# A change to a kernel

A Trainium2 kernel in raw Bass. Each change is traced through the code before it is run; then its result is given, and at the end why.

## The inputs

From the reference program:

~~~python
kernel_name = 'mk_flamingo_gated_d1_seqx_r4_5b3756'
~~~

The reference program's inputs, by name, type and shape:

~~~text
x: float32 [8, 256, 1024]
ctx_4096: float32 [8, 256, 1024]
g_xattn: float32 [1]
g_ffn: float32 [1]
L0_ffn_gate_w: float32 [2752, 1024]
L0_ffn_up_w: float32 [2752, 1024]
L0_ffn_down_w: float32 [1024, 2752]
L0_ffn_gate_w_scale: float32 []
L0_ffn_up_w_scale: float32 []
L0_ffn_down_w_scale: float32 []
L0_ffn_gate_in_scale: float32 []
L0_ffn_up_in_scale: float32 []
L0_ffn_down_in_scale: float32 []
~~~

## The kernel

This version passes the check below.

~~~python
from contextlib import ExitStack
import concourse.bass as bass
from concourse import mybir
P = 128
BATCH, SEQ, DIM, INNER = 8, 256, 1024, 2752
TT = SEQ // P
KD = DIM // P
HALVES = DIM // 512
PAIRS = -(-INNER // 256)
KI = 2 * PAIRS
TAIL = INNER - (PAIRS - 1) * 256
DTAIL = INNER - (KI - 1) * P
FULL = PAIRS - 1
EPS = 1e-5
FP8_MAX = 448.0
MIN_NORMAL = 2.0 ** -6
ROUND = 2.0 ** 20
SCORE_SCALE = float(SEQ) ** -0.5
WARM = (56, 20, 150)
def gated_xattn_ffn(nc, x, ctx, ctx_t, scalars, gate_main, gate_tail, up_main, up_tail,
                    down_main, down_tail, out):
    f32, bf16, u16 = mybir.dt.float32, mybir.dt.bfloat16, mybir.dt.uint16
    ALU, ACT, AX = mybir.AluOpType, mybir.ActivationFunctionType, mybir.AxisListType
    es = ExitStack()
    with es:
        def sb(name, shape, dt):
            return es.enter_context(nc.sbuf_tensor(name, shape, dt))
        def ps(name):
            return es.enter_context(nc.psum_tensor(name, [P, 512], f32))
        def sem(name):
            return es.enter_context(nc.semaphore(name))
        w_gate = sb("w_gate", [P, PAIRS, KD, 256], bf16)
        w_up = sb("w_up", [P, PAIRS, KD, 256], bf16)
        w_down = sb("w_down", [P, KI, DIM], bf16)
        hq = sb("hq", [P, KI, SEQ], bf16)
        qT = sb("qT", [P, 2, KD, SEQ], bf16)
        xs = [sb(f"x_row{i}", [P, TT, DIM], f32) for i in range(2)]
        ctx_sb = sb("ctx_sb", [P, TT, DIM], f32)
        ctxT = sb("ctxT", [P, KD, SEQ], f32)
        lnT = sb("lnT", [P, KD, SEQ], f32)
        z = lnT[:, :, :].rearrange("p (s a) n -> p s (a n)", s=2)
        qrow = sb("qrow", [P, 2, DIM], bf16)
        stage = qrow[:, :, :].rearrange("p a n -> p (a n)").bitcast(f32).rearrange("p (s n) -> p s n", s=2)
        probs = stage[:, 1, :].rearrange("p (t c) -> p t c", t=TT)
        zmag = sb("zmag", [P, 2, DIM], bf16)
        act_sb = sb("act_sb", [P, 2, 512], f32)
        hmag = sb("hmag", [P, 2, 512], bf16)
        ident = sb("ident", [P, P], f32)
        ident_b = sb("ident_b", [P, P], bf16)
        sc = sb("sc", [P, 8], f32)
        fac = sb("fac", [P, 8], f32)
        stats = sb("stats", [P, TT, HALVES, 6], f32)
        mv = sb("mv", [P, TT, 2], f32)
        veps = sb("veps", [P, TT], f32)
        rstd = sb("rstd", [P, TT], f32)
        nhalf = sb("nhalf", [P, TT], f32)
        nm = sb("nm", [P, TT], f32)
        rs2 = sb("rs2", [P, TT, 2], f32)
        nm2 = sb("nm2", [P, TT, 2], f32)
        rs2r = sb("rs2r", [P, TT, 2], f32)
        nm2r = sb("nm2r", [P, TT, 2], f32)
        mx = sb("mx", [P, TT], f32)
        nmx = sb("nmx", [P, TT], f32)
        den = sb("den", [P, TT], f32)
        rden = sb("rden", [P, TT], f32)
        ps_gate = [ps("ps_gate0"), ps("ps_gate1")]
        ps_up = [ps("ps_up0"), ps("ps_up1")]
        ps_down = [ps("ps_down0"), ps("ps_down1")]
        ps_misc = [ps("ps_misc0"), ps("ps_misc1")]
        s_scal = sem("scalars_loaded")
        s_x = [[sem(f"x_loaded{i}_{t}") for t in range(TT)] for i in range(2)]
        s_ctx = sem("ctx_loaded")
        s_ctxt = sem("ctxT_loaded")
        s_wgu = [sem(f"gate_up_weights{p}") for p in range(PAIRS)]
        s_wd = [sem(f"down_weights{h}") for h in range(2)]
        s_store = [sem(f"out_stored{t}") for t in range(TT)]
        s_pad = sem("padding_zeroed")
        s_ident = sem("identity_zeroed")
        s_const = sem("constants_ready")
        s_tanh = sem("tanh_ready")
        s_fac = sem("factors_ready")
        s_var = sem("variance_ready")
        s_rstd = sem("rstd_ready")
        s_nm1 = sem("norm1_ready")
        s_staged = sem("ln_staged")
        s_lnx = sem("ln_transposed")
        s_lne = sem("lnT_written")
        s_score = sem("scores_done")
        s_max = sem("max_ready")
        s_exp = sem("exp_done")
        s_prob = sem("probs_ready")
        s_att = sem("attended")
        s_x1 = sem("x1_ready")
        s_nm2 = sem("norm2_ready")
        s_zmag = sem("scaled_z_ready")
        s_z = sem("z_ready")
        s_q = sem("q_ready")
        s_qx = sem("q_transposed")
        s_qe = sem("qT_written")
        s_gate = sem("gate_done")
        s_up = sem("up_done")
        s_silu = sem("silu_done")
        s_h = sem("hidden_made")
        s_hq = sem("hidden_quantised")
        s_down = sem("down_done")
        s_out = sem("out_ready")
        s_dve = sem("dve_chain")
        NG = TT * HALVES
        NJ = 2 * TT
        def first(b):
            return isinstance(b, int) and b == 0
        block = es.enter_context(nc.Block())
        @block.sync
        def _(sp):
            sp.dma_start(sc[:, :], scalars.to_broadcast([P, 8])).then_inc(s_scal, 16)
            def load_x(a, t, odd):
                sp.dma_start(xs[odd][:, t, :], x[bass.ds(a, 1), t * P:(t + 1) * P, :].rearrange("o p n -> p (o n)"))\
                    .then_inc(s_x[odd][t], 16)
            def load_ctxt(a):
                sp.dma_start(ctxT[:, :, :], ctx_t[bass.ds(a, 1), :, :, :].rearrange("o p k n -> p (o k) n"))\
                    .then_inc(s_ctxt, 16)
            def load_ctx(a):
                sp.dma_start(ctx_sb[:, :, :], ctx[bass.ds(a, 1), :, :].rearrange("o (t p) n -> p (o t) n", p=P))\
                    .then_inc(s_ctx, 16)
            def store(b, t, odd):
                sp.wait_ge(s_out, NG * b + HALVES * (t + 1))
                sp.dma_start(out[bass.ds(b, 1), t * P:(t + 1) * P, :].rearrange("o p n -> p (o n)"), xs[odd][:, t, :])\
                    .then_inc(s_store[t], 16)
            def row(b, odd, following):
                if following:
                    sp.wait_ge(s_score, TT * b + 2 * TT)
                    load_ctxt(b + 2)
                    sp.wait_ge(s_att, NG * b + 2 * NG)
                    load_ctx(b + 2)
                for t in range(TT):
                    store(b, t, odd)
                    if following:
                        sp.wait_ge(s_store[t], 16 * b + 16)
                        load_x(b + 2, t, odd)
            for t in range(TT):
                load_x(0, t, 0)
            load_ctxt(0)
            load_ctx(0)
            for t in range(TT):
                load_x(1, t, 1)
            sp.wait_ge(s_score, TT)
            load_ctxt(1)
            sp.wait_ge(s_att, NG)
            load_ctx(1)
            with sp.Fori(0, BATCH - 3, 2) as b:
                row(b, 0, True)
                row(b + 1, 1, True)
            row(BATCH - 2, 0, False)
            row(BATCH - 1, 1, False)
            for t in range(TT):
                sp.wait_ge(s_store[t], 16 * BATCH)
        @block.gpsimd
        def _(pool):
            pool.memset(w_down[DTAIL:P, KI - 1, :], 0.0).then_inc(s_pad, 1)
            pool.wait_ge(s_pad, 1)
            pool.memset(nhalf[:, :], -0.5).then_inc(s_const, 1)
            pool.memset(ident[:, :], 0.0).then_inc(s_ident, 1)
            pool.memset(ident_b[:, :], 0.0).then_inc(s_ident, 1)
            pool.wait_ge(s_const, 1)
            pool.wait_ge(s_ident, 2)
            for m in (ident, ident_b):
                pool.affine_select(out=m[:, :], in_=m[:, :], compare_op=ALU.not_equal, fill=1.0,
                                   base=0, pattern=[[-1, P]], channel_multiplier=1).then_inc(s_const, 1)
            def inverse_root(n, t):
                pool.wait_ge(s_var, n + 1)
                pool.tensor_tensor(rstd[:, t:t + 1], veps[:, t:t + 1], nhalf[:, t:t + 1], ALU.pow)\
                    .then_inc(s_rstd, 1)
            def load_pair(p):
                pool.dma_start(w_gate[:, p, :, :], gate_main[:, p, :, :]).then_inc(s_wgu[p], 16)
                pool.dma_start(w_up[:, p, :, :], up_main[:, p, :, :]).then_inc(s_wgu[p], 16)
            load_pair(0)
            load_pair(1)
            for t in range(TT):
                inverse_root(t, t)
            for p in range(2, FULL):
                load_pair(p)
            pool.dma_start(w_gate[:, FULL, :, 0:TAIL], gate_tail).then_inc(s_wgu[FULL], 16)
            pool.dma_start(w_up[:, FULL, :, 0:TAIL], up_tail).then_inc(s_wgu[FULL], 16)
            for t in range(TT):
                inverse_root(TT + t, t)
            half = KI // 2
            pool.dma_start(w_down[:, 0:half, :], down_main[:, 0:half, :]).then_inc(s_wd[0], 16)
            pool.dma_start(w_down[:, half:KI - 1, :], down_main[:, half:KI - 1, :]).then_inc(s_wd[1], 16)
            pool.dma_start(w_down[0:DTAIL, KI - 1, :], down_tail).then_inc(s_wd[1], 16)
            with pool.Fori(1, BATCH) as a:
                for n in range(2 * TT):
                    inverse_root(2 * TT * a + n, n % TT)
        @block.scalar
        def _(act):
            act.wait_ge(s_scal, 16)
            act.activation(fac[:, 0:2], sc[:, 0:2], ACT.Tanh).then_inc(s_tanh, 1)
            def ln_stage(a, i, odd):
                t, h = divmod(i, HALVES)
                if h == 0:
                    act.wait_ge(s_nm1, TT * a + t + 1)
                if i >= 2:
                    act.wait_ge(s_lnx, NG * a + i - 1)
                act.activation(stage[:, i % 2, :], xs[odd][:, t, h * 512:(h + 1) * 512], ACT.Identity,
                               bias=nm[:, t:t + 1], scale=rstd[:, t:t + 1]).then_inc(s_staged, 1)
            def ln_evac(a, i):
                t, h = divmod(i, HALVES)
                act.wait_ge(s_lnx, NG * a + i + 1)
                act.activation(lnT[:, 4 * h:4 * h + 4, t * P:(t + 1) * P],
                               ps_misc[i % 2][:, :].rearrange("p (k n) -> p k n", n=P), ACT.Copy)\
                    .then_inc(s_lne, 1)
            def exps(a):
                for t in range(TT):
                    act.wait_ge(s_max, TT * a + t + 1)
                    act.activation(probs[:, t, :], ps_misc[t][:, 0:SEQ], ACT.Exp, bias=nmx[:, t:t + 1],
                                   scale=SCORE_SCALE, accum_out=den[:, t:t + 1]).then_inc(s_exp, 1)
            def make_z(a, j, odd):
                w, t = divmod(j, TT)
                if w == 0:
                    act.wait_ge(s_nm2, TT * a + t + 1)
                if j >= 2:
                    act.wait_ge(s_q, NJ * a + j - 1)
                act.activation(zmag[:, j % 2, :], xs[odd][:, t, :], ACT.Identity,
                               bias=nm2r[:, t, w:w + 1], scale=rs2r[:, t, w:w + 1]).then_inc(s_zmag, 1)
                act.activation(z[:, j % 2, :], xs[odd][:, t, :], ACT.Identity,
                               bias=nm2[:, t, w:w + 1], scale=rs2[:, t, w:w + 1]).then_inc(s_z, 1)
            def q_evac(a, j):
                w, t = divmod(j, TT)
                act.wait_ge(s_qx, NJ * a + j + 1)
                act.activation(qT[:, w, :, t * P:(t + 1) * P],
                               ps_misc[(j + 1) % 2][:, :].bitcast(bf16).rearrange("p (k n) -> p k n", n=P), ACT.Copy)\
                    .then_inc(s_qe, 1)
            def silu(b, p):
                act.wait_ge(s_gate, PAIRS * b + p + 1)
                if p >= 2 or not first(b):
                    act.wait_ge(s_hq, PAIRS * b + p - 1)
                if p < FULL:
                    act.activation(act_sb[:, p % 2, :], ps_gate[p % 2][:, :], ACT.Silu,
                                   scale=fac[:, 2:3]).then_inc(s_silu, 1)
                else:
                    act.activation(act_sb[:, p % 2, 0:SEQ], ps_gate[p % 2][:, 0:SEQ], ACT.Silu, scale=fac[:, 2:3])
                    act.activation(act_sb[0:DTAIL, p % 2, SEQ:2 * SEQ], ps_gate[p % 2][0:DTAIL, SEQ:2 * SEQ],
                                   ACT.Silu, scale=fac[0:DTAIL, 2:3]).then_inc(s_silu, 1)
            for i in range(NG):
                ln_stage(0, i, 0)
            exps(0)
            make_z(0, 0, 0)
            make_z(0, 1, 0)
            make_z(0, 2, 0)
            q_evac(0, 0)
            q_evac(0, 1)
            make_z(0, 3, 0)
            act.wait_ge(s_fac, 1)
            def row(b, odd, following):
                a = b + 1
                for p in range(PAIRS):
                    if following:
                        if p == 1:
                            ln_stage(a, 0, 1 - odd)
                            ln_stage(a, 1, 1 - odd)
                        if p == 2:
                            ln_evac(a, 0)
                            ln_evac(a, 1)
                        if p == 3:
                            ln_stage(a, 2, 1 - odd)
                            ln_stage(a, 3, 1 - odd)
                        if p == 4:
                            ln_evac(a, 2)
                            ln_evac(a, 3)
                        if p == 5:
                            exps(a)
                        if p == 8:
                            make_z(a, 0, 1 - odd)
                        if p == 9:
                            make_z(a, 1, 1 - odd)
                    silu(b, p)
                    if p == 0 and first(b):
                        q_evac(b, 2)
                        q_evac(b, 3)
                if following:
                    make_z(a, 2, 1 - odd)
                    make_z(a, 3, 1 - odd)
                    q_evac(a, 0)
                    q_evac(a, 1)
                    q_evac(a, 2)
                    q_evac(a, 3)
            row(0, 0, True)
            with act.Fori(1, BATCH - 2, 2) as b:
                row(b, 1, True)
                row(b + 1, 0, True)
            row(BATCH - 1, 1, False)
        @block.tensor
        def _(pe):
            pe.wait_ge(s_const, 3)
            def ln_transposes(a, i):
                pe.wait_ge(s_staged, NG * a + i + 1)
                if i >= 2:
                    pe.wait_ge(s_lne, NG * a + i - 1)
                elif not first(a):
                    pe.wait_ge(s_qe, NJ * a)
                for k in range(4):
                    m = pe.transpose(ps_misc[i % 2][:, k * P:(k + 1) * P], stage[:, i % 2, k * P:(k + 1) * P],
                                     ident[:, :])
                m.then_inc(s_lnx, 1)
            def scores(a):
                pe.wait_ge(s_lne, NG * a + NG)
                pe.wait_ge(s_ctxt, 16 * a + 16)
                for t in range(TT):
                    for k in range(KD):
                        m = pe.matmul(ps_misc[t][:, 0:SEQ], lnT[:, k, t * P:(t + 1) * P],
                                      ctxT[:, k, :], start=(k == 0), stop=(k == KD - 1))
                    m.then_inc(s_score, 1)
            def keep_warm(n):
                for _ in range(n):
                    pe.matmul(ps_down[0][:, 0:P], ident_b[:, :], ident_b[:, :], start=True, stop=True)
            def attend(a, g):
                c, h = divmod(g, HALVES)
                if g == 0:
                    pe.wait_ge(s_prob, a + 1)
                    pe.wait_ge(s_ctx, 16 * a + 16)
                if g >= 2:
                    pe.wait_ge(s_x1, NG * a + g - 1)
                for t in range(TT):
                    m = pe.matmul(ps_misc[(g + 1) % 2][:, :], probs[:, t, c * P:(c + 1) * P],
                                  ctx_sb[:, t, h * 512:(h + 1) * 512], start=(t == 0), stop=(t == TT - 1))
                m.then_inc(s_att, 1)
            def q_transposes(a, j):
                pe.wait_ge(s_q, NJ * a + j + 1)
                if j >= 2:
                    pe.wait_ge(s_qe, NJ * a + j - 1)
                else:
                    pe.wait_ge(s_x1, NG * a + NG - 1 + j)
                for k in range(KD):
                    m = pe.transpose(ps_misc[(j + 1) % 2][:, :].bitcast(bf16)[:, k * P:(k + 1) * P],
                                     qrow[:, j % 2, k * P:(k + 1) * P], ident_b[:, :])
                m.then_inc(s_qx, 1)
            def product(b, p, w):
                if p == 0:
                    pe.wait_ge(s_qe, NJ * b + TT * (w + 1))
                if w == 0:
                    pe.wait_ge(s_wgu[p], 32)
                    if p >= 2 or not first(b):
                        pe.wait_ge(s_h, PAIRS * b + p - 1)
                wt, bank, done = ((w_gate, ps_gate, s_gate), (w_up, ps_up, s_up))[w]
                for i in range(2 if p < FULL else 1):
                    for k in range(KD):
                        m = pe.matmul(bank[p % 2][:, i * SEQ:(i + 1) * SEQ], wt[:, p, k, i * P:(i + 1) * P],
                                      qT[:, w, k, :], start=(k == 0), stop=(k == KD - 1))
                if p == FULL and w == 0:
                    for k in range(KD):
                        m = pe.matmul(ps_gate[p % 2][0:DTAIL, SEQ:2 * SEQ], w_gate[:, p, k, P:TAIL], qT[:, 0, k, :],
                                      start=(k == 0), stop=(k == KD - 1))
                        pe.matmul(ps_up[p % 2][DTAIL:2 * DTAIL, SEQ:2 * SEQ], w_up[:, p, k, P:TAIL], qT[:, 1, k, :],
                                  start=(k == 0), stop=(k == KD - 1))
                m.then_inc(done, 1)
            def down(b, g, k0, k1):
                t, h = divmod(g, HALVES)
                if k0 == 0 and (g >= 2 or not first(b)):
                    pe.wait_ge(s_out, NG * b + g - 1)
                for k in range(k0, k1):
                    if g == 0 and k % 2 == 0:
                        pe.wait_ge(s_hq, PAIRS * b + k // 2 + 1)
                    if g == 0 and k == 0:
                        pe.wait_ge(s_wd[0], 16)
                    if g == 0 and k == KI // 2:
                        pe.wait_ge(s_wd[1], 32)
                    m = pe.matmul(ps_down[g % 2][:, :], hq[:, k, t * P:(t + 1) * P],
                                  w_down[:, k, h * 512:(h + 1) * 512], start=(k == 0), stop=(k == KI - 1))
                if k1 == KI:
                    m.then_inc(s_down, 1)
            keep_warm(WARM[0])
            for i in range(NG):
                ln_transposes(0, i)
            scores(0)
            keep_warm(WARM[1])
            for g in range(NG):
                attend(0, g)
            keep_warm(WARM[2])
            q_transposes(0, 0)
            q_transposes(0, 1)
            pe.wait_ge(s_pad, 1)
            def row(b, following):
                a = b + 1
                for p in range(PAIRS):
                    if p != 1 or not first(b):
                        product(b, p, 0)
                    if p == 0 and first(b):
                        product(b, 1, 0)
                        q_transposes(b, 2)
                        q_transposes(b, 3)
                    if following:
                        if p == 1:
                            ln_transposes(a, 0)
                            ln_transposes(a, 1)
                        if p == 4:
                            scores(a)
                        if p == 6:
                            attend(a, 2)
                            attend(a, 3)
                    product(b, p, 1)
                    if following:
                        if p == 3:
                            ln_transposes(a, 2)
                            ln_transposes(a, 3)
                        if p == 5:
                            attend(a, 0)
                            attend(a, 1)
                down(b, 0, 0, KI - 4)
                down(b, 1, 0, KI // 2)
                down(b, 0, KI - 4, KI)
                down(b, 1, KI // 2, KI)
                if following:
                    q_transposes(a, 0)
                    q_transposes(a, 1)
                down(b, 2, 0, KI)
                if following:
                    q_transposes(a, 2)
                down(b, 3, 0, KI)
                if following:
                    q_transposes(a, 3)
            row(0, True)
            with pe.Fori(1, BATCH - 1) as b:
                row(b, True)
            row(BATCH - 1, False)
        @block.vector
        def _(dve):
            marks = [0]
            def mark(ins):
                marks[0] += 1
                ins.then_inc(s_dve, 1)
                return marks[0]
            def need(n):
                dve.wait_ge(s_dve, n)
            def fence():
                need(marks[0])
                dve.sem_clear(s_dve)
                marks[0] = 0
            dve.wait_ge(s_scal, 16)
            need(mark(dve.reciprocal(fac[:, 5:8], sc[:, 5:8])))
            dve.scalar_tensor_tensor(out=fac[:, 2:3], in0=sc[:, 2:3], scalar=-1.0, in1=sc[:, 5:6],
                                     op0=ALU.mult, op1=ALU.mult)
            need(mark(dve.scalar_tensor_tensor(out=fac[:, 3:4], in0=sc[:, 3:4], scalar=sc[:, 6:7], in1=fac[:, 7:8],
                                               op0=ALU.mult, op1=ALU.mult)))
            need(mark(dve.tensor_scalar(fac[:, 3:4], fac[:, 3:4], -1.0, None, ALU.mult)))
            dve.wait_ge(s_tanh, 1)
            dve.scalar_tensor_tensor(out=fac[:, 4:5], in0=sc[:, 4:5], scalar=sc[:, 7:8], in1=fac[:, 1:2],
                                     op0=ALU.mult, op1=ALU.mult).then_inc(s_fac, 1)
            dve.wait_ge(s_fac, 1)
            def tile_stats(t, h, odd):
                return mark(dve.bn_stats(stats[:, t, h, :], xs[odd][:, t, h * 512:(h + 1) * 512]))
            def aggregate(t):
                return mark(dve.bn_aggr(mv[:, t, :], stats[:, t, :, :].rearrange("p h s -> p (h s)")))
            def variance(t):
                dve.tensor_scalar(veps[:, t:t + 1], mv[:, t:t + 1, 1], EPS, None, ALU.add).then_inc(s_var, 1)
            def ln1_stats(a, t, odd):
                dve.wait_ge(s_x[odd][t], 8 * a + 16 - 8 * odd)
                for h in range(HALVES):
                    n = tile_stats(t, h, odd)
                need(n)
                need(aggregate(t))
                variance(t)
            def norm1(a, t):
                dve.wait_ge(s_rstd, 2 * TT * a + t + 1)
                dve.scalar_tensor_tensor(out=nm[:, t:t + 1], in0=mv[:, t:t + 1, 0], scalar=-1.0,
                                         in1=rstd[:, t:t + 1], op0=ALU.mult, op1=ALU.mult).then_inc(s_nm1, 1)
            def norm2(a, t):
                dve.wait_ge(s_rstd, 2 * TT * a + TT + t + 1)
                n = mark(dve.tensor_scalar(rs2[:, t, :], fac[:, 5:7], rstd[:, t:t + 1], None, ALU.mult))
                need(n)
                n = mark(dve.tensor_scalar(nm2[:, t, :], rs2[:, t, :], mv[:, t:t + 1, 0], -1.0, ALU.mult, ALU.mult))
                dve.tensor_scalar(rs2r[:, t, :], rs2[:, t, :], ROUND, None, ALU.mult)
                need(n)
                dve.tensor_scalar(nm2r[:, t, :], nm2[:, t, :], ROUND, None, ALU.mult).then_inc(s_nm2, 1)
            def maxima(a, t):
                dve.wait_ge(s_score, TT * a + t + 1)
                need(mark(dve.reduce_max(mx[:, t:t + 1], ps_misc[t][:, 0:SEQ], AX.X)))
                dve.tensor_scalar(nmx[:, t:t + 1], mx[:, t:t + 1], -SCORE_SCALE, None, ALU.mult).then_inc(s_max, 1)
            def normalise(a, t):
                dve.wait_ge(s_exp, TT * a + t + 1)
                need(mark(dve.reciprocal(rden[:, t:t + 1], den[:, t:t + 1])))
                last = dve.tensor_scalar(probs[:, t, :], probs[:, t, :], rden[:, t:t + 1], None, ALU.mult)
                if t == TT - 1:
                    last.then_inc(s_prob, 1)
            def residual1(a, g, odd):
                c, h = divmod(g, HALVES)
                dve.wait_ge(s_att, NG * a + g + 1)
                at = xs[odd][:, c, h * 512:(h + 1) * 512]
                return dve.scalar_tensor_tensor(out=at, in0=ps_misc[(g + 1) % 2][:, :], scalar=fac[:, 0:1], in1=at,
                                                op0=ALU.mult, op1=ALU.add).then_inc(s_x1, 1)
            def attended(a, t, odd):
                for h in range(HALVES):
                    residual1(a, t * HALVES + h, odd)
                dve.wait_ge(s_x1, NG * a + HALVES * (t + 1))
                for h in range(HALVES):
                    n = tile_stats(t, h, odd)
                need(n)
                need(aggregate(t))
                variance(t)
            at = {}
            def hidden_product(b, p):
                dve.wait_ge(s_silu, PAIRS * b + p + 1)
                dve.wait_ge(s_up, PAIRS * b + p + 1)
                if p < FULL:
                    v = act_sb[:, p % 2, :]
                    dve.scalar_tensor_tensor(out=v, in0=ps_up[p % 2][:, :], scalar=fac[:, 3:4], in1=v,
                                             op0=ALU.mult, op1=ALU.mult).then_inc(s_h, 1)
                else:
                    v = act_sb[:, p % 2, 0:SEQ]
                    dve.scalar_tensor_tensor(out=v, in0=ps_up[p % 2][:, 0:SEQ], scalar=fac[:, 3:4], in1=v,
                                             op0=ALU.mult, op1=ALU.mult)
                    v = act_sb[0:DTAIL, p % 2, SEQ:2 * SEQ]
                    dve.scalar_tensor_tensor(out=v, in0=ps_up[p % 2][DTAIL:2 * DTAIL, SEQ:2 * SEQ],
                                             scalar=fac[0:DTAIL, 3:4], in1=v, op0=ALU.mult, op1=ALU.mult)\
                        .then_inc(s_h, 1)
            def hidden_exponent(b, p):
                dve.wait_ge(s_h, PAIRS * b + p + 1)
                high = act_sb[:, p % 2, :].bitcast(u16).rearrange("p (n two) -> p n two", two=2)[:, :, 1]
                at["exponent"] = mark(dve.tensor_scalar(hmag[:, p % 2, :].bitcast(u16), high, 0x7F80, 0x0040,
                                                        ALU.bitwise_and, ALU.bitwise_or))
            def hidden_range(p):
                need(at["exponent"])
                m = hmag[:, p % 2, :]
                at["magnitude"] = mark(dve.tensor_scalar(m, m, 1.5 * MIN_NORMAL, 1.5 * 2.0 ** 8, ALU.max, ALU.min))
            def hidden_add(p):
                need(at["magnitude"])
                v = act_sb[:, p % 2, :]
                at["sum"] = mark(dve.scalar_tensor_tensor(out=v, in0=hmag[:, p % 2, :], scalar=ROUND, in1=v,
                                                          op0=ALU.mult, op1=ALU.add))
            def hq_pair(p):
                return hq[:, 2 * p:2 * p + 2, :].rearrange("p a n -> p (a n)")
            def hidden_subtract(b, p):
                if p == 0 and not first(b):
                    dve.wait_ge(s_down, NG * b)
                need(at["sum"])
                at["rounded"] = mark(dve.scalar_tensor_tensor(out=hq_pair(p), in0=hmag[:, p % 2, :], scalar=-ROUND,
                                                              in1=act_sb[:, p % 2, :], op0=ALU.mult, op1=ALU.add))
            def hidden_clip(p):
                need(at["rounded"])
                dve.tensor_scalar(hq_pair(p), hq_pair(p), FP8_MAX, -FP8_MAX, ALU.min, ALU.max).then_inc(s_hq, 1)
            row_at = {}
            def row_exponent(a, j):
                dve.wait_ge(s_zmag, NJ * a + j + 1)
                m = zmag[:, j % 2, :].bitcast(u16)
                row_at["exponent", j] = mark(dve.tensor_scalar(m, m, 0x7F80, 0x0040, ALU.bitwise_and, ALU.bitwise_or))
            def row_add(a, j):
                dve.wait_ge(s_z, NJ * a + j + 1)
                need(row_at["exponent", j])
                v = z[:, j % 2, :]
                row_at["sum", j] = mark(dve.scalar_tensor_tensor(
                    out=v, in0=zmag[:, j % 2, :], scalar=1.5 * MIN_NORMAL * ROUND, in1=v, op0=ALU.max, op1=ALU.add))
            def row_subtract(a, j):
                if j >= 2:
                    dve.wait_ge(s_qx, NJ * a + j - 1)
                need(row_at["sum", j])
                row_at["rounded", j] = mark(dve.scalar_tensor_tensor(
                    out=qrow[:, j % 2, :], in0=zmag[:, j % 2, :], scalar=1.5 * MIN_NORMAL * ROUND, in1=z[:, j % 2, :],
                    op0=ALU.max, op1=ALU.subtract))
            def row_clip(j):
                need(row_at["rounded", j])
                dve.tensor_scalar(qrow[:, j % 2, :], qrow[:, j % 2, :], FP8_MAX, -FP8_MAX, ALU.min, ALU.max)\
                    .then_inc(s_q, 1)
            def residual2(b, g, odd):
                t, h = divmod(g, HALVES)
                dve.wait_ge(s_down, NG * b + g + 1)
                at = xs[odd][:, t, h * 512:(h + 1) * 512]
                dve.scalar_tensor_tensor(out=at, in0=ps_down[g % 2][:, :], scalar=fac[:, 4:5], in1=at,
                                         op0=ALU.mult, op1=ALU.add).then_inc(s_out, 1)
            for t in range(TT):
                ln1_stats(0, t, 0)
            for t in range(TT):
                norm1(0, t)
            for i in range(NG):
                t, h = divmod(i, HALVES)
                dve.wait_ge(s_lnx, i + 1)
                dve.tensor_copy(lnT[:, 4 * h:4 * h + 4, t * P:(t + 1) * P],
                                ps_misc[i % 2][:, :].rearrange("p (k n) -> p k n", n=P)).then_inc(s_lne, 1)
            for t in range(TT):
                maxima(0, t)
            for t in range(TT):
                normalise(0, t)
            attended(0, 0, 0)
            norm2(0, 0)
            attended(0, 1, 0)
            norm2(0, 1)
            row_exponent(0, 0)
            row_add(0, 0)
            row_exponent(0, 1)
            row_subtract(0, 0)
            row_add(0, 1)
            row_clip(0)
            row_subtract(0, 1)
            row_exponent(0, 2)
            row_clip(1)
            row_add(0, 2)
            row_exponent(0, 3)
            row_subtract(0, 2)
            row_add(0, 3)
            row_clip(2)
            row_subtract(0, 3)
            row_clip(3)
            def row(b, odd, following):
                fence()
                a = b + 1
                for p in range(PAIRS):
                    if following:
                        if p == 0:
                            ln1_stats(a, 0, 1 - odd)
                            norm1(a, 0)
                        if p == 4:
                            for t in range(TT):
                                maxima(a, t)
                        if p == 6:
                            for t in range(TT):
                                attended(a, t, 1 - odd)
                    hidden_product(b, p)
                    if following and p == 2:
                        norm1(a, 1)
                    if p >= 1:
                        hidden_subtract(b, p - 1)
                    hidden_exponent(b, p)
                    if p >= 1:
                        hidden_clip(p - 1)
                    hidden_range(p)
                    if following:
                        if p == 1:
                            ln1_stats(a, 1, 1 - odd)
                        if p == 6:
                            for t in range(TT):
                                norm2(a, t)
                        if p == 4:
                            for t in range(TT):
                                normalise(a, t)
                        if p == 8:
                            row_exponent(a, 0)
                        if p == 9:
                            row_add(a, 0)
                        if p == 10:
                            row_exponent(a, 1)
                    hidden_add(p)
                    if following and p == 9:
                        row_subtract(a, 0)
                if following:
                    row_clip(0)
                hidden_subtract(b, PAIRS - 1)
                hidden_clip(PAIRS - 1)
                if following:
                    row_add(a, 1)
                    row_subtract(a, 1)
                    row_clip(1)
                residual2(b, 0, odd)
                if following:
                    row_exponent(a, 2)
                    row_add(a, 2)
                    row_exponent(a, 3)
                    row_subtract(a, 2)
                residual2(b, 1, odd)
                if following:
                    row_add(a, 3)
                    row_clip(2)
                    row_subtract(a, 3)
                    row_clip(3)
                residual2(b, 2, odd)
                residual2(b, 3, odd)
            row(0, 0, True)
            with dve.Fori(1, BATCH - 2, 2) as b:
                row(b, 1, True)
                row(b + 1, 0, True)
            row(BATCH - 1, 1, False)
def kernel(x, ctx_4096, g_xattn, g_ffn, L0_ffn_gate_w, L0_ffn_up_w, L0_ffn_down_w, L0_ffn_gate_w_scale,
           L0_ffn_up_w_scale, L0_ffn_down_w_scale, L0_ffn_gate_in_scale, L0_ffn_up_in_scale, L0_ffn_down_in_scale):
    import numpy as np
    import concourse.bacc as bacc
    from concourse.bass_utils import run_bass_kernel_spmd
    def up_pairs(w):
        w = np.asarray(w)
        main = w[:FULL * 256].reshape(FULL, 256, KD, P).transpose(3, 0, 2, 1)
        tail = w[FULL * 256:].reshape(TAIL, KD, P).transpose(2, 1, 0)
        return np.ascontiguousarray(main), np.ascontiguousarray(tail)
    gate_main, gate_tail = up_pairs(L0_ffn_gate_w)
    up_main, up_tail = up_pairs(L0_ffn_up_w)
    down = np.asarray(L0_ffn_down_w)
    down_main = np.ascontiguousarray(down[:, :(KI - 1) * P].reshape(DIM, KI - 1, P).transpose(2, 1, 0))
    down_tail = np.ascontiguousarray(down[:, (KI - 1) * P:].transpose(1, 0))
    ctx = np.ascontiguousarray(np.asarray(ctx_4096))
    ctx_t = np.ascontiguousarray(ctx.reshape(BATCH, SEQ, KD, P).transpose(0, 3, 2, 1))
    scalars = np.concatenate([np.asarray(s).reshape(1, 1) for s in (
        g_xattn, g_ffn, L0_ffn_gate_w_scale, L0_ffn_up_w_scale, L0_ffn_down_w_scale,
        L0_ffn_gate_in_scale, L0_ffn_up_in_scale, L0_ffn_down_in_scale)], axis=1)
    nc = bacc.Bacc("TRN2", target_bir_lowering=False, num_devices=1)
    arrays, args = {}, []
    for name, a in (("x", np.ascontiguousarray(np.asarray(x))), ("ctx", ctx), ("ctx_t", ctx_t), ("scalars", scalars),
                    ("gate_main", gate_main), ("gate_tail", gate_tail), ("up_main", up_main),
                    ("up_tail", up_tail), ("down_main", down_main), ("down_tail", down_tail)):
        arrays[name] = a
        args.append(nc.dram_tensor(name, a.shape, mybir.dt.from_np(a.dtype), kind="ExternalInput").ap())
    args.append(nc.dram_tensor("out", (BATCH, SEQ, DIM), mybir.dt.float32, kind="ExternalOutput").ap())
    gated_xattn_ffn(nc, *args)
    r = run_bass_kernel_spmd(nc, [arrays], core_ids=[0])
    return r.results[0]["out"]
~~~

## The check

Each version is built for the chip and then run in the instruction-level simulator with its race detector on. The run must end, and the outputs must be finite and agree with the reference within bounds. A version can fail by a data race, a semaphore race, a deadlock, NaN or inf, wrong values, a read of memory that it has not written, or a refusal by the build. The simulator fills memory that was never written with NaN and refuses most reads of bytes that still belong to an earlier tile. The race detector takes semaphore waits and drains, with what follows from them, as order. Queue order serves between TensorE's matmuls and transposes, except in the row-tile case below; on another engine it does not order a compute instruction's write after an earlier compute instruction's read, whatever the distance. It also counts as data races, when nothing orders them, two engines on one PSUM bank and 32-partition quadrant, reads included; two matmuls from different row tiles of one tiling mode into one bank and quadrant; and two Pool instructions in which different Q7 cores both read or both write the same 16 partitions, the cores being counted from each operand's start partition. A wait on an engine's compute instruction covers its earlier compute instructions. Most reads of SBUF or PSUM bytes last written under another tensor's name are refused, padding included.

## Change 1, to the kernel above

~~~diff
--- before.py
+++ after.py
@@ -17,7 +17,7 @@
 ROUND = 2.0 ** 20
 SCORE_SCALE = float(SEQ) ** -0.5
 WARM = (56, 20, 150)
-def gated_xattn_ffn(nc, x, ctx, ctx_t, scalars, gate_main, gate_tail, up_main, up_tail,
+def gated_xattn_ffn(nc, x, x_t, ctx, ctx_t, scalars, gate_main, gate_tail, up_main, up_tail,
                     down_main, down_tail, out):
     f32, bf16, u16 = mybir.dt.float32, mybir.dt.bfloat16, mybir.dt.uint16
     ALU, ACT, AX = mybir.AluOpType, mybir.ActivationFunctionType, mybir.AxisListType
@@ -37,11 +37,10 @@
         xs = [sb(f"x_row{i}", [P, TT, DIM], f32) for i in range(2)]
         ctx_sb = sb("ctx_sb", [P, TT, DIM], f32)
         ctxT = sb("ctxT", [P, KD, SEQ], f32)
-        lnT = sb("lnT", [P, KD, SEQ], f32)
-        z = lnT[:, :, :].rearrange("p (s a) n -> p s (a n)", s=2)
+        xT = sb("xT", [P, KD, SEQ], f32)
+        z = xT[:, :, :].rearrange("p (s a) n -> p s (a n)", s=2)
         qrow = sb("qrow", [P, 2, DIM], bf16)
-        stage = qrow[:, :, :].rearrange("p a n -> p (a n)").bitcast(f32).rearrange("p (s n) -> p s n", s=2)
-        probs = stage[:, 1, :].rearrange("p (t c) -> p t c", t=TT)
+        probs = qrow[:, 1, :].bitcast(f32).rearrange("p (t c) -> p t c", t=TT)
         zmag = sb("zmag", [P, 2, DIM], bf16)
         act_sb = sb("act_sb", [P, 2, 512], f32)
         hmag = sb("hmag", [P, 2, 512], bf16)
@@ -54,7 +53,8 @@
         veps = sb("veps", [P, TT], f32)
         rstd = sb("rstd", [P, TT], f32)
         nhalf = sb("nhalf", [P, TT], f32)
-        nm = sb("nm", [P, TT], f32)
+        means = sb("means", [P, TT, P], f32)
+        srstd = sb("srstd", [P, TT], f32)
         rs2 = sb("rs2", [P, TT, 2], f32)
         nm2 = sb("nm2", [P, TT, 2], f32)
         rs2r = sb("rs2r", [P, TT, 2], f32)
@@ -69,6 +69,7 @@
         ps_misc = [ps("ps_misc0"), ps("ps_misc1")]
         s_scal = sem("scalars_loaded")
         s_x = [[sem(f"x_loaded{i}_{t}") for t in range(TT)] for i in range(2)]
+        s_xt = sem("xT_loaded")
         s_ctx = sem("ctx_loaded")
         s_ctxt = sem("ctxT_loaded")
         s_wgu = [sem(f"gate_up_weights{p}") for p in range(PAIRS)]
@@ -81,10 +82,9 @@
         s_fac = sem("factors_ready")
         s_var = sem("variance_ready")
         s_rstd = sem("rstd_ready")
-        s_nm1 = sem("norm1_ready")
-        s_staged = sem("ln_staged")
-        s_lnx = sem("ln_transposed")
-        s_lne = sem("lnT_written")
+        s_copied = sem("means_copied")
+        s_mean = sem("means_transposed")
+        s_centred = sem("xT_centred")
         s_score = sem("scores_done")
         s_max = sem("max_ready")
         s_exp = sem("exp_done")
@@ -116,6 +116,9 @@
             def load_x(a, t, odd):
                 sp.dma_start(xs[odd][:, t, :], x[bass.ds(a, 1), t * P:(t + 1) * P, :].rearrange("o p n -> p (o n)"))\
                     .then_inc(s_x[odd][t], 16)
+            def load_xt(a):
+                sp.dma_start(xT[:, :, :], x_t[bass.ds(a, 1), :, :, :].rearrange("o p k n -> p (o k) n"))\
+                    .then_inc(s_xt, 16)
             def load_ctxt(a):
                 sp.dma_start(ctxT[:, :, :], ctx_t[bass.ds(a, 1), :, :, :].rearrange("o p k n -> p (o k) n"))\
                     .then_inc(s_ctxt, 16)
@@ -134,11 +137,15 @@
                     load_ctx(b + 2)
                 for t in range(TT):
                     store(b, t, odd)
+                    if following and t == 0:
+                        sp.wait_ge(s_q, NJ * b + 2 * NJ)
+                        load_xt(b + 2)
                     if following:
                         sp.wait_ge(s_store[t], 16 * b + 16)
                         load_x(b + 2, t, odd)
             for t in range(TT):
                 load_x(0, t, 0)
+            load_xt(0)
             load_ctxt(0)
             load_ctx(0)
             for t in range(TT):
@@ -147,6 +154,8 @@
             load_ctxt(1)
             sp.wait_ge(s_att, NG)
             load_ctx(1)
+            sp.wait_ge(s_q, NJ)
+            load_xt(1)
             with sp.Fori(0, BATCH - 3, 2) as b:
                 row(b, 0, True)
                 row(b + 1, 1, True)
@@ -194,25 +203,11 @@
         def _(act):
             act.wait_ge(s_scal, 16)
             act.activation(fac[:, 0:2], sc[:, 0:2], ACT.Tanh).then_inc(s_tanh, 1)
-            def ln_stage(a, i, odd):
-                t, h = divmod(i, HALVES)
-                if h == 0:
-                    act.wait_ge(s_nm1, TT * a + t + 1)
-                if i >= 2:
-                    act.wait_ge(s_lnx, NG * a + i - 1)
-                act.activation(stage[:, i % 2, :], xs[odd][:, t, h * 512:(h + 1) * 512], ACT.Identity,
-                               bias=nm[:, t:t + 1], scale=rstd[:, t:t + 1]).then_inc(s_staged, 1)
-            def ln_evac(a, i):
-                t, h = divmod(i, HALVES)
-                act.wait_ge(s_lnx, NG * a + i + 1)
-                act.activation(lnT[:, 4 * h:4 * h + 4, t * P:(t + 1) * P],
-                               ps_misc[i % 2][:, :].rearrange("p (k n) -> p k n", n=P), ACT.Copy)\
-                    .then_inc(s_lne, 1)
             def exps(a):
                 for t in range(TT):
                     act.wait_ge(s_max, TT * a + t + 1)
                     act.activation(probs[:, t, :], ps_misc[t][:, 0:SEQ], ACT.Exp, bias=nmx[:, t:t + 1],
-                                   scale=SCORE_SCALE, accum_out=den[:, t:t + 1]).then_inc(s_exp, 1)
+                                   scale=srstd[:, t:t + 1], accum_out=den[:, t:t + 1]).then_inc(s_exp, 1)
             def make_z(a, j, odd):
                 w, t = divmod(j, TT)
                 if w == 0:
@@ -240,8 +235,6 @@
                     act.activation(act_sb[:, p % 2, 0:SEQ], ps_gate[p % 2][:, 0:SEQ], ACT.Silu, scale=fac[:, 2:3])
                     act.activation(act_sb[0:DTAIL, p % 2, SEQ:2 * SEQ], ps_gate[p % 2][0:DTAIL, SEQ:2 * SEQ],
                                    ACT.Silu, scale=fac[0:DTAIL, 2:3]).then_inc(s_silu, 1)
-            for i in range(NG):
-                ln_stage(0, i, 0)
             exps(0)
             make_z(0, 0, 0)
             make_z(0, 1, 0)
@@ -254,18 +247,6 @@
                 a = b + 1
                 for p in range(PAIRS):
                     if following:
-                        if p == 1:
-                            ln_stage(a, 0, 1 - odd)
-                            ln_stage(a, 1, 1 - odd)
-                        if p == 2:
-                            ln_evac(a, 0)
-                            ln_evac(a, 1)
-                        if p == 3:
-                            ln_stage(a, 2, 1 - odd)
-                            ln_stage(a, 3, 1 - odd)
-                        if p == 4:
-                            ln_evac(a, 2)
-                            ln_evac(a, 3)
                         if p == 5:
                             exps(a)
                         if p == 8:
@@ -291,22 +272,22 @@
         @block.tensor
         def _(pe):
             pe.wait_ge(s_const, 3)
-            def ln_transposes(a, i):
-                pe.wait_ge(s_staged, NG * a + i + 1)
-                if i >= 2:
-                    pe.wait_ge(s_lne, NG * a + i - 1)
-                elif not first(a):
+            def transpose_means(a):
+                pe.wait_ge(s_copied, TT * a + TT)
+                if not first(a):
                     pe.wait_ge(s_qe, NJ * a)
-                for k in range(4):
-                    m = pe.transpose(ps_misc[i % 2][:, k * P:(k + 1) * P], stage[:, i % 2, k * P:(k + 1) * P],
-                                     ident[:, :])
-                m.then_inc(s_lnx, 1)
+                for t in range(TT):
+                    m = pe.matmul(ps_misc[1][:, t * P:(t + 1) * P], means[:, t, :], ident[:, :], start=True, stop=True)
+                m.then_inc(s_mean, 1)
             def scores(a):
-                pe.wait_ge(s_lne, NG * a + NG)
                 pe.wait_ge(s_ctxt, 16 * a + 16)
                 for t in range(TT):
                     for k in range(KD):
-                        m = pe.matmul(ps_misc[t][:, 0:SEQ], lnT[:, k, t * P:(t + 1) * P],
+                        if t == 0 and k % 4 == 0:
+                            pe.wait_ge(s_centred, NG * a + k // 4 + 1)
+                        if t == 1 and k == 0:
+                            pe.wait_ge(s_centred, NG * a + NG)
+                        m = pe.matmul(ps_misc[t][:, 0:SEQ], xT[:, k, t * P:(t + 1) * P],
                                       ctxT[:, k, :], start=(k == 0), stop=(k == KD - 1))
                     m.then_inc(s_score, 1)
             def keep_warm(n):
@@ -368,8 +349,7 @@
                 if k1 == KI:
                     m.then_inc(s_down, 1)
             keep_warm(WARM[0])
-            for i in range(NG):
-                ln_transposes(0, i)
+            transpose_means(0)
             scores(0)
             keep_warm(WARM[1])
             for g in range(NG):
@@ -388,9 +368,8 @@
                         q_transposes(b, 2)
                         q_transposes(b, 3)
                     if following:
-                        if p == 1:
-                            ln_transposes(a, 0)
-                            ln_transposes(a, 1)
+                        if p == 2:
+                            transpose_means(a)
                         if p == 4:
                             scores(a)
                         if p == 6:
@@ -398,9 +377,6 @@
                             attend(a, 3)
                     product(b, p, 1)
                     if following:
-                        if p == 3:
-                            ln_transposes(a, 2)
-                            ln_transposes(a, 3)
                         if p == 5:
                             attend(a, 0)
                             attend(a, 1)
@@ -434,6 +410,7 @@
                 need(marks[0])
                 dve.sem_clear(s_dve)
                 marks[0] = 0
+            dve.wait_ge(s_const, 3)
             dve.wait_ge(s_scal, 16)
             need(mark(dve.reciprocal(fac[:, 5:8], sc[:, 5:8])))
             dve.scalar_tensor_tensor(out=fac[:, 2:3], in0=sc[:, 2:3], scalar=-1.0, in1=sc[:, 5:6],
@@ -458,10 +435,19 @@
                 need(n)
                 need(aggregate(t))
                 variance(t)
-            def norm1(a, t):
-                dve.wait_ge(s_rstd, 2 * TT * a + t + 1)
-                dve.scalar_tensor_tensor(out=nm[:, t:t + 1], in0=mv[:, t:t + 1, 0], scalar=-1.0,
-                                         in1=rstd[:, t:t + 1], op0=ALU.mult, op1=ALU.mult).then_inc(s_nm1, 1)
+                dve.tensor_scalar(means[:, t, :], ident[:, :], 0.0, mv[:, t:t + 1, 0], ALU.mult, ALU.add)\
+                    .then_inc(s_copied, 1)
+            def norm1(a):
+                dve.wait_ge(s_rstd, 2 * TT * a + TT)
+                return mark(dve.tensor_scalar(srstd[:, :], rstd[:, :], SCORE_SCALE, None, ALU.mult))
+            def centre(a, t):
+                if t == 0:
+                    dve.wait_ge(s_mean, a + 1)
+                    dve.wait_ge(s_xt, 16 * a + 16)
+                for h in range(2):
+                    at = xT[:, 4 * h:4 * h + 4, t * P:(t + 1) * P]
+                    mean = ps_misc[1][:, t * P:(t + 1) * P].rearrange("p (o n) -> p o n", o=1).to_broadcast([P, 4, P])
+                    dve.tensor_tensor(at, at, mean, ALU.subtract).then_inc(s_centred, 1)
             def norm2(a, t):
                 dve.wait_ge(s_rstd, 2 * TT * a + TT + t + 1)
                 n = mark(dve.tensor_scalar(rs2[:, t, :], fac[:, 5:7], rstd[:, t:t + 1], None, ALU.mult))
@@ -473,7 +459,8 @@
             def maxima(a, t):
                 dve.wait_ge(s_score, TT * a + t + 1)
                 need(mark(dve.reduce_max(mx[:, t:t + 1], ps_misc[t][:, 0:SEQ], AX.X)))
-                dve.tensor_scalar(nmx[:, t:t + 1], mx[:, t:t + 1], -SCORE_SCALE, None, ALU.mult).then_inc(s_max, 1)
+                dve.scalar_tensor_tensor(out=nmx[:, t:t + 1], in0=mx[:, t:t + 1], scalar=-1.0, in1=srstd[:, t:t + 1],
+                                         op0=ALU.mult, op1=ALU.mult).then_inc(s_max, 1)
             def normalise(a, t):
                 dve.wait_ge(s_exp, TT * a + t + 1)
                 need(mark(dve.reciprocal(rden[:, t:t + 1], den[:, t:t + 1])))
@@ -566,13 +553,9 @@
                                          op0=ALU.mult, op1=ALU.add).then_inc(s_out, 1)
             for t in range(TT):
                 ln1_stats(0, t, 0)
-            for t in range(TT):
-                norm1(0, t)
-            for i in range(NG):
-                t, h = divmod(i, HALVES)
-                dve.wait_ge(s_lnx, i + 1)
-                dve.tensor_copy(lnT[:, 4 * h:4 * h + 4, t * P:(t + 1) * P],
-                                ps_misc[i % 2][:, :].rearrange("p (k n) -> p k n", n=P)).then_inc(s_lne, 1)
+            norm1(0)
+            centre(0, 0)
+            centre(0, 1)
             for t in range(TT):
                 maxima(0, t)
             for t in range(TT):
@@ -604,7 +587,6 @@
                     if following:
                         if p == 0:
                             ln1_stats(a, 0, 1 - odd)
-                            norm1(a, 0)
                         if p == 4:
                             for t in range(TT):
                                 maxima(a, t)
@@ -613,7 +595,7 @@
                                 attended(a, t, 1 - odd)
                     hidden_product(b, p)
                     if following and p == 2:
-                        norm1(a, 1)
+                        norm1(a)
                     if p >= 1:
                         hidden_subtract(b, p - 1)
                     hidden_exponent(b, p)
@@ -623,6 +605,8 @@
                     if following:
                         if p == 1:
                             ln1_stats(a, 1, 1 - odd)
+                        if p in (2, 3):
+                            centre(a, p - 2)
                         if p == 6:
                             for t in range(TT):
                                 norm2(a, t)
@@ -645,10 +629,10 @@
                 if following:
                     row_add(a, 1)
                     row_subtract(a, 1)
+                    row_exponent(a, 2)
                     row_clip(1)
                 residual2(b, 0, odd)
                 if following:
-                    row_exponent(a, 2)
                     row_add(a, 2)
                     row_exponent(a, 3)
                     row_subtract(a, 2)
@@ -680,6 +664,8 @@
     down = np.asarray(L0_ffn_down_w)
     down_main = np.ascontiguousarray(down[:, :(KI - 1) * P].reshape(DIM, KI - 1, P).transpose(2, 1, 0))
     down_tail = np.ascontiguousarray(down[:, (KI - 1) * P:].transpose(1, 0))
+    x = np.ascontiguousarray(np.asarray(x))
+    x_t = np.ascontiguousarray(x.reshape(BATCH, SEQ, KD, P).transpose(0, 3, 2, 1))
     ctx = np.ascontiguousarray(np.asarray(ctx_4096))
     ctx_t = np.ascontiguousarray(ctx.reshape(BATCH, SEQ, KD, P).transpose(0, 3, 2, 1))
     scalars = np.concatenate([np.asarray(s).reshape(1, 1) for s in (
@@ -687,7 +673,7 @@
         L0_ffn_gate_in_scale, L0_ffn_up_in_scale, L0_ffn_down_in_scale)], axis=1)
     nc = bacc.Bacc("TRN2", target_bir_lowering=False, num_devices=1)
     arrays, args = {}, []
-    for name, a in (("x", np.ascontiguousarray(np.asarray(x))), ("ctx", ctx), ("ctx_t", ctx_t), ("scalars", scalars),
+    for name, a in (("x", x), ("x_t", x_t), ("ctx", ctx), ("ctx_t", ctx_t), ("scalars", scalars),
                     ("gate_main", gate_main), ("gate_tail", gate_tail), ("up_main", up_main),
                     ("up_tail", up_tail), ("down_main", down_main), ("down_tail", down_tail)):
         arrays[name] = a
~~~

### Trace

1. Hunks in order.
 - Signature gains `x_t`. Buffer `lnT` becomes `xT` (same shape), and `z` aliases it. `stage` goes, and `probs` is now the f32 view of `qrow[:, 1, :]`.
 - `nm` goes; `means` [P,2,128] f32 and `srstd` [P,2] arrive. Semaphores `s_nm1`, `s_staged`, `s_lnx`, `s_lne` go; `s_xt`, `s_copied`, `s_mean`, `s_centred` arrive.
 - SP: `load_xt`, called for 0, for 1 after `s_q >= NJ`, and in `row` after `store(b,0)` with `s_q >= NJ*b + 2*NJ`.
 - ACT: `ln_stage` and `ln_evac` go; `exps` scales by `srstd`.
 - PE: `transpose_means` into `ps_misc[1]` columns 0-255; `scores` waits on `s_centred`.
 - DVE: waits `s_const >= 3`; `ln1_stats` writes `means`; `norm1`, `maxima` rewritten; `centre` arrives; `row_exponent(a,2)` moves before `row_clip(1)`.
 - Host: builds `x_t`.

2. Space. `means` adds 1024 bytes and `srstd` 8, `nm` drops 8. Sum per partition: w_gate 11*8*256*2 = 45056, w_up 45056, w_down 22*1024*2 = 45056, hq 11264, qT 8192, xs 16384, ctx_sb 8192, ctxT 8192, xT 8192, qrow 4096, zmag 4096, act_sb 4096, hmag 2048, ident 512, ident_b 256, means 1024, smalls about 350. Total is about 212,060 bytes; the limit is about 212,800. That is within 5 KiB, so exactly: 45056*3 = 135168; +11264 = 146432; +8192 = 154624; +16384 = 171008; +24576 = 195584; +8192 = 203776; +4096 = 207872; +2048 = 209920; +768 = 210688; +1024 = 211712. Smalls: sc 32, fac 32, stats 96, mv 16, veps, rstd, nhalf, srstd 32, rs2, nm2, rs2r, nm2r 64, mx, nmx, den, rden 32: 304. Total 212,016, about 800 below about 212,800. If each small tensor is padded to 32 bytes, 16 tensors take 15*32+96 = 576, giving 212,288, still below. The Trainium skill gives about 208 KiB usable on trn2, so it fits.

3. Mathematics. Scores were (x-mean)*rstd · ctx; now (x-mean)·ctx, times rstd per query row inside Exp. Query is the output partition (xT column t*P+m), so `srstd[:, t]` is per partition. `nmx = -mx*srstd`, and srstd is positive, so max is preserved. `x_t[b,p,k,n] = x[b,n,k*128+p]` matches ctx_t. The values agree apart from rounding.

4. Means. `tensor_scalar(means[:, t, :], ident, 0.0, mv[:, t:t+1, 0], mult, add)` gives mean[n] in row n, every column. An immediate and a pointer scalar mix is already used in `norm2`. The matmul has lhsT = means[n, m], rhs = ident[n, j]: out[m, j] = mean[j]. Every partition holds the mean by query, as required. `ident` is final at `s_const` 3; DVE and PE both wait for it. `s_const` counts nhalf 1, then two selects: 3. Good. That wait on two Pool selects: different instructions, both required, total 3.

5. `centre` operands. `at` is [P,4,128] at stride 256 elements, mean is PSUM broadcast to [P,4,128] with step 0. One PSUM tensor input only, which the skill permits. In-place exact overlap. Is `.to_broadcast([P,4,P])` on a [P,1,128] view legal? `scalars.to_broadcast([P, 8])` broadcasts a size-1 dimension of a [1,8] view in the passing code, so the same form applies.

6. `means` reuse, WAR: DVE rewrites `means[:, 0]` at row b p 0 for a = b+1 while PE read them for the previous a in `transpose_means`. DVE had `wait_ge(s_mean, a_prev+1)` in `centre(·,0)`, earlier. Ordered.

7. `s_copied`: a*2+2 before the transposes. `variance` then `means` read mv after `need(aggregate(t))`. mv next written by `attended` at p 6; same-engine write after read of mv by the means write: DVE waits later for `s_mean` which follows `s_copied`. The `veps` WAR against Pool: `s_rstd` wait in `norm1(a)` covers it.

8. `norm1`: `s_rstd >= 4a+2`. Pool order is LN1 t0, t1, then LN2 t0, t1. Pool's write of rstd[:,0] for LN2 follows `s_var` from `attended`, after DVE read rstd for `srstd`. The mark on `srstd` is not awaited directly; the reader `maxima` waits `s_score` only, then `need(mark(reduce_max))`, whose mark number exceeds that of `srstd`. In row a: later needs (e.g. `hidden_range(2)` needs the exponent mark) exceed it. So visible to DVE. ACT `exps` waits `s_max`, an increment on a later DVE instruction, covering it. Row 0 likewise: `centre` has no needs, but `maxima(0,0)` needs the reduce mark. Good.

9. `srstd` overwritten next row by `norm1`: readers ACT exps, ordered through `s_exp` in `normalise`; DVE nmx through `s_max`→ACT→`s_exp`. Closed. Pool rewriting `rstd` for a+1 LN1 after `norm2` reads: Pool waits `s_var` on a later DVE instruction; covered.

10. Is the removed `norm1(a,0)` at p 0 important to Pool's overwriting? `ln1_stats(a,1)` writes veps[:,1] whose last Pool read was awaited by `norm2(t=1)`. Yes.

11. `transpose_means(a)` at p 2 writes `ps_misc[1]`. Prior users: q_transposes for row b, evacuated by ACT, `s_qe >= NJ*a` = all four of row b. In row 0: q_evac(0,2), (0,3) follow silu(0,0), giving 4. Good. For a=0: nothing earlier. Bank 0: scores t 0 writes `ps_misc[0]`; after `s_qe` NJ*a waited earlier on PE. Good.

12. `scores` t 0 in bank 0 starts after `s_centred` 4a+1 while DVE `centre` reads bank 1: different banks. t 1 writes bank 1 after `s_centred` 4a+4, all reads done. k 0-3 need t 0, h 0 (value 1); k 4-7 value 2. t 1 waits for 4. Right. DVE increments are ordered on one engine.

13. Deadlock test in row b. PE p 2: product(2,0) needs `s_h` 11b+1, then `transpose_means` needs `s_copied` 2a+2, made by `ln1_stats(a,1)` at DVE p 1, after hidden_product(1). hidden_product(1) needs up(1), issued before PE p 2. DVE p 2: hidden_product(2) needs product(2,1), issued after transpose_means: fine. norm1 then `centre(a,0)` after it needs `s_mean`. `scores` at PE p 4, before product(4,1): needs `centre(a,1)` at DVE p 3, after hidden_product(3), whose up(3) precedes. Then `maxima` at DVE p 4 before hidden_product(4). exps at ACT p 5, DVE `normalise` at p 4 after hidden_range: ACT's p 4 silu is already done. Does exps wait behind anything? No. PE `attend(a,0)` after product(5,1), as before.

14. `load_xt` in SP. xT for a=1 waits `s_q >= 4`. `s_q` is incremented by `row_clip`, 4 in row 0; the last `row_subtract(0,3)` reading z precedes `row_clip(3)`, and PE reads of xT are before. ACT writes of z were before `s_z`. Ordered. In SP `row(0)`: `store(0,0)` then `s_q >= 8`: row a=1's clips, last one after residual2(1). `store(b,0)` waits `s_out` NG*b+2, both before. SP then loads xT(2) and continues with `load_x`. Does DVE's `row_clip(3)` of row b need anything of SP's later actions? It needs `s_qx`, zmag; x(b+1) was loaded earlier. No cycle.
 Trip b=5: load_xt(7), `s_q >= 28`, which is a=6: good. DMA `s_xt`: one in flight at a time? load_xt(1) after s_q 4, which follows centre(0) waiting `s_xt` 16. Yes.

15. Timing of SP in row b: `load_ctxt(b+2)` waits `s_score` 2b+4, i.e. scores(b+1); `s_att` 4b+8. DVE `ln1_stats(b+2)` waits x(b+2), loaded after store(b). Unchanged but for the `s_q` wait, satisfied within row b.

16. z against xT: `make_z(a, 0)` at ACT p 8 writes xT after scores(a) read it. ACT waits `s_nm2`, DVE after `s_att`, PE after scores. For j 1, z half 1: same. ACT needs DVE's centre writes done: implied. After load_xt, `centre` reads xT: `s_xt` waited at t 0. The DMA write after ACT z writes: `s_q` chain through `s_z`. Good.

17. `probs` aliases `qrow[:,1]`. Previously `stage` staging waited `s_nm1`/`s_lnx`; those waits are gone. `exps(a)` writes `probs` after `s_max` ← `s_score` ← PE scores, after q_transposes(b, 3) in PE order and `s_qe` wait on PE. DVE writes of qrow: before `s_q`. Ordered. `row_subtract(a,0)` writes qrow half 0: prior PE reader q_transposes(b,2). DVE waited `s_mean` or `s_score` since, and PE waited `s_qe`; closed. Half 1: `row_subtract(a,1)` after attend reads of probs, with `s_att` waited. Uninitialised name issue: `probs` is the same tensor `qrow`.

18. The moved `row_exponent(a,2)`: writes zmag[:,0] in place, waits `s_zmag` 4a+3. make_z(a,2) on ACT comes after silu(b,10) and waits `s_q >= 4a+1`, met by `row_clip(0)`, already issued before `row_add(a,1)`. Its ACT writes of zmag half 0 follow `row_subtract(a,0)`, covered by `row_clip(0)`. `row_clip(1)` is not needed by make_z(2), nor by its z write. make_z(3) waits `s_q` 4a+2, from clip 1. q_evac(a,0) comes after make_z(3). No cycle. PE `q_transposes(a,0)` waits `s_q` 4a+1. Fine.

19. DVE-ACT `nmx`, `mx` WAR: `maxima(a)` rewrites nmx after `normalise(a-1)` waited `s_exp`. Good. `ps_misc[1]` in `exps` against DVE `maxima(a,1)`: exps(t=0) is on bank 0 while reduce_max t 1 is on bank 1; ACT t 1 waits `s_max`. Bank 0: `s_max` t 0 follows. PE attend g 0 writes bank 1 after `s_prob`. Fine.

20. Fence: `sem_clear(s_dve)` after need(marks). In row 0 marks before it include norm1's; `need(marks[0])` covers all increments. In Fori both rows emit equal counts between fences: the count resets at each fence; at Fori entry marks come from row(0), whose tail equals the odd row's. Row with following emits norm1 once (was twice) equally in all. Consistent.

21. In the prologue, PE waits `s_copied` 2; DVE's ln1_stats then `norm1(0)` needs Pool `s_rstd` 2. Pool inverse_root comes after load_pair issue. No cycle. Mean columns 0-255 only are read by `centre`, all written.

22. Weighing: no fault found. The riskiest new access is the DMA refill of `xT`, an alias of `z`, closed by `sp.wait_ge(s_q, NJ * b + 2 * NJ)`; next is `ps_misc[1]` between the mean matmuls and the t 1 scores, closed by `pe.wait_ge(s_centred, NG * a + NG)`. Remaining risk is the narrow SBUF margin and rounding near FP8 quantisation steps. The forecast is a pass.

Verdict before the run: it passes the check (chance of passing: 84 in 100).

### Result

The version passed the check.

## Why change 1 passed

A near version failed with a data race:

~~~text
PsumBankConflict: PSUM bank conflict (core 0): PE WRITE(ps_misc1) and the earlier DVE READ(ps_misc1) both use PSUM bank 7, partitions 0-31, and nothing orders them: the earlier instruction is DVE instruction #20 and engine PE is only synchronized with DVE instructions through #19.
Prior Instruction I-2585 : DVE TensorTensor out=[dt.float32@xT_set+1152:[[2048, 128], [256, 4], [1, 128]]] in=[dt.float32@xT_set+1152:[[2048, 128], [256, 4], [1, 128]], dt.float32@ps_misc1_set+128:[[512, 128], [0, 4], [1, 128]]] op=AluOpType.subtract  update:S[xT_centred]++1
[cut]
~~~

From that version to this one:

~~~diff
--- before.py
+++ after.py
@@ -284,6 +284,8 @@
                 for t in range(TT):
                     for k in range(KD):
-                        if k % 4 == 0:
-                            pe.wait_ge(s_centred, NG * a + HALVES * t + k // 4 + 1)
+                        if t == 0 and k % 4 == 0:
+                            pe.wait_ge(s_centred, NG * a + k // 4 + 1)
+                        if t == 1 and k == 0:
+                            pe.wait_ge(s_centred, NG * a + NG)
                         m = pe.matmul(ps_misc[t][:, 0:SEQ], xT[:, k, t * P:(t + 1) * P],
                                       ctxT[:, k, :], start=(k == 0), stop=(k == KD - 1))
~~~

The place where it could most easily have broken is `ps_misc[1]`. `transpose_means` leaves the means there. The four subtracts of `centre` read them, and then the t = 1 scores overwrite the same bank.

Each subtract raises `s_centred` by one, so only 4a + 4 says that all four reads are over. The passing code waits for exactly that before the first t = 1 matmul: `if t == 1 and k == 0: pe.wait_ge(s_centred, NG * a + NG)`. The t = 0 scores go to `ps_misc[0]`, so their earlier waits of 4a + 1 and 4a + 2 need to cover only the halves of `xT`.

The near version waited for `NG * a + HALVES * t + k // 4 + 1`, which is 4a + 3 at t = 1, k = 0. The fourth subtract could still be reading. The message names that read: `xT_set+1152` is 4·256 + 128, so h = 1, t = 1, with the means at `ps_misc1_set+128`. PE is synchronized through DVE instruction #19, while the reader is #20.

The deciding rule stands in the message and in the Trainium skill's page on PSUM: two engines on one bank and quadrant must be ordered, reads included. For the pair on bank 7, the changed wait supplies that order.

On a chip. No chip run of this version is shown, and a pass in the simulator leaves that open.

The trace in hindsight. Step 12 decided it: "t 1 writes bank 1 after `s_centred` 4a+4, all reads done".

Step 20's "emits norm1 once (was twice)" is true of the calls but not of the marks, which are what the fence counts. The old `norm1` raised `s_nm1` and made no mark, so the marks of `norm1` per row went from zero to one. The conclusion stands, since every row with `following` makes the same one.

Step 10 asks whether the removed `norm1(a,0)` is important and ends with "Yes". Its own reason, that `norm2` had already awaited Pool's last read of `veps[:,1]`, shows instead that the removed call is not needed for that order.

Step 5 rested the broadcast's legality on an analogy with `scalars.to_broadcast`. The near version's message prints the operand as `[0, 4]` in a program that was built, and the pass confirms it. The pass also settles the SBUF margin of step 2 and the FP8 rounding doubt of step 22, for the build and these inputs only.

To carry over. When a change puts a broadcast operand in a PSUM bank that a later matmul overwrites, count the increments of all its readers. Check that the first overwriting matmul waits for the last of them, not only for the operand half that it consumes.
